# A change to a kernel

A Trainium2 kernel in raw Bass. Each change is traced through the code before it is run; then its result is given, and at the end why.

## The inputs

From the reference program:

~~~python
kernel_name = 'mk_seq_postln_d1_jaxref_r4_6ea376'
~~~

The reference program's inputs, by name, type and shape:

~~~text
L0_attn_x: float32 [1, 4096, 256]
L0_attn_Wqkv_w: float32 [256, 256]
L0_attn_Wqkv_b: float32 [256]
L0_attn_U: float32 [16, 32]
L0_attn_Wo_w: float32 [256, 256]
L0_ffn_w1_w: float32 [1024, 256]
L0_ffn_w1_s: float32 [1024]
L0_ffn_w2_w: float32 [1024, 256]
L0_ffn_w2_s: float32 [1024]
L0_ffn_h1_w: float32 [1024, 1024]
L0_ffn_h1_s: float32 [1024]
L0_ffn_h2_w: float32 [1024, 1024]
L0_ffn_h2_s: float32 [1024]
L0_ffn_w3_w: float32 [256, 1024]
L0_ffn_w3_s: float32 [256]
~~~

## The kernel

This version passes the check below. Parts that the changes do not touch are left out, as marked.

~~~python
from contextlib import ExitStack
import numpy as np
import concourse.bass as bass
from concourse import mybir
F32, F32R, BF16, I32 = mybir.dt.float32, mybir.dt.float32r, mybir.dt.bfloat16, mybir.dt.int32
ALU = mybir.AluOpType
ACT = mybir.ActivationFunctionType
AX = mybir.AxisListType
P = 128
N, D, H = 4096, 256, 16
DK = D // H
HALF = DK // 2
NT = N // P
QW = 512
NQ = N // QW
TQ = QW // P
HT = NT // H
KT = N // P
DC = D // P
HID = 1024
HC = HID // P
VW = 32
BL = 4
NBLK = H // BL
KQ = 8
KEYS = KQ * P
QPB = KT // KQ
PAIRS = 2 * KT
NB_ALL = NQ * NBLK
SLOTS = 3
RING = 6
ROUND = 1.5 * 2.0 ** 23
EPS = 1e-5
YS = 2
XB, FB = 3, 4
WCHUNKS = (2 * DC * HID + 2 * HC * HID + HC * D) // QW
SUM_LOW, SUM_HIGH = 1e-26, 1e37
class Steps:
    def __init__(self, eng, sem, base=0):
        self.eng, self.sem, self.base, self.n = eng, sem, base, 0
    def did(self, ins):
        ins.then_inc(self.sem, 1)
        self.n += 1
    def settle(self):
        self.eng.wait_ge(self.sem, self.base + self.n)
def postln_block(nc, a, out):
    ctx = ExitStack()
    with ctx:
        def sb(name, shape, dt):
            return ctx.enter_context(nc.sbuf_tensor(name, shape, dt))
        def sem(name):
            return ctx.enter_context(nc.semaphore(name))
        KSD = nc.dram_tensor("KSD", (H, 2 * DK, N), F32).ap()
        QSD = nc.dram_tensor("QSD", (H, 2 * DK + 2, N), F32).ap()
        ident = sb("ident", [P, P], F32)
        identb = sb("identb", [P, P], BF16)
        sgn = sb("sgn", [P, 2, DC, D], BF16)
        alpha = sb("alpha", [P, 2, D], F32)
        s3 = sb("s3", [P, D], F32)
        s12 = sb("s12", [P, 4, HC], F32)
        mx = sb("mx", [P, 2, 3, TQ], F32)
        ma = sb("ma", [P, 3, TQ], F32)
        qTb = sb("qTb", [P, TQ * DC, P], BF16)
        sm = sb("sm", [P, 8, H], F32)
        st = sb("st", [P, 2, TQ, 6], F32)
        mv = sb("mv", [P, 2, TQ, 2], F32)
        rs = sb("rs", [P, 2, 2, TQ], F32)
        yq = sb("yq", [P, TQ, D], F32)
        same = sb("same", [P, QW], F32)
        flag = sb("flag", [1, 2], I32)
        epsc = sb("epsc", [P, 1], F32)
        def scope(*shapes):
            with ExitStack() as life:
                return [life.enter_context(nc.sbuf_tensor(*shape)) for shape in shapes]
        def weight_tiles(life, exact):
            dt, tag = (F32R, "r") if exact else (F32, "f")
            return [life.enter_context(nc.sbuf_tensor(name + tag, shape, dt)) for name, shape in (
                ("w12", [P, 2, DC, HID]), ("wh1", [P, HC, HID]), ("wh2", [P, HC, HID]), ("w3", [P, HC, D]))]
        def mlp_memory(exact, weights):
            dt, tag, parts = (F32R, "r", 2) if exact else (F32, "f", 1)
            xb, yb, qb2, SL, hf, a, b, x1 = scope(
                ("xb" + tag, [P, XB * TQ, D], F32),
                ("yb" + tag, [P, TQ * D], F32),
                ("qb2" + tag, [P, TQ, D], BF16),
                ("SL" + tag, [P, 2, QW], F32),
                ("hf" + tag, [P, FB, QW], F32),
                ("hidden_a" + tag, [P, parts, HC, QW], dt),
                ("hidden_b" + tag, [P, parts, HC, QW], dt), ("x1T" + tag, [P, parts, DC, QW], dt))
            w12, h1, h2, w3 = weights
            return xb, yb, qb2, SL, hf, w12, [h1, h2], w3, [a, b], x1
        mlp = {}
        with ExitStack() as life:
            weights = weight_tiles(life, True)
            PB, KSL, QSL, V17, accS, Y, LS, rl = scope(
                ("PB", [P, RING, 2 * QW], F32),
                ("KSL", [P, 2, 2, KEYS], F32R),
                ("QSL", [P, 2, 2, QW], F32R),
                ("V17", [P, NT, H, DK + 1], F32),
                ("accS", [P, QW], F32),
                ("Y", [P, YS, H, DK], F32),
                ("LS", [P, NB_ALL, H], F32),
                ("rl", [P, H], F32))
            mlp[True] = mlp_memory(True, weights)
            MK, MQ, mrow = scope(("MK", [P, N], F32R), ("MQ", [P, N], F32R), ("mrow", [P, 2, P], F32R))
        with ExitStack() as life:
            mlp[False] = mlp_memory(False, weight_tiles(life, False))
        TD, TP, xg, xq, qb, rq, rk, rkT, sqq, sqk, qhl, khl, sqn, shr, rotq, rotk, bias, UTt, gblk, ones, nbk, kmp = scope(
            ("TD", [P, 4 * QW], F32), ("TP", [P, 4 * QW], F32),
            ("xg", [P, 2, TQ, D], F32), ("xq", [P, TQ, D], F32), ("qb", [P, TQ, D], BF16),
            ("rq", [P, TQ, H, DK], F32), ("rk", [P, TQ, H, DK], F32), ("rkT", [P, 2, QW], F32),
            ("sqq", [P, 2, QW], F32R), ("sqk", [P, 2, QW], F32R),
            ("qhl", [P, 2, 2, QW], F32R), ("khl", [P, 2, 2, QW], F32R),
            ("sqn", [H, N], F32), ("shr", [H, 2, QW], F32R),
            ("rotq", [P, 2, NT, HALF], F32), ("rotk", [P, 2, HT * H * HALF], F32), ("bias", [P, D], F32),
            ("UTt", [2 * DK, P], F32), ("gblk", [P, P], F32), ("ones", [P, P], F32),
            ("nbk", [P, 2, H], F32R), ("kmp", [H, 4 * H], F32))
        PS = ctx.enter_context(nc.psum_tensor("PS", [P, 8, QW], F32))
        ACC, MISC = PS[:, 6, :], PS[:, 7, :]
        MISCB = MISC.bitcast(BF16).rearrange("p (a b) -> p a b", b=P)
        W = TD[:, 0:1024].rearrange("p (w c d) -> p w c d", w=2, d=D)
        WA = TD[:, 1024:2048].rearrange("p (w c d) -> p w c d", w=2, d=D)
        WB = TP[:, 0:1024].rearrange("p (w c d) -> p w c d", w=2, d=D)
        WSG = TP[:, 1024:1536].bitcast(BF16).rearrange("p (w c d) -> p w c d", w=2, d=D)
        wc = [yq[:, :, :].rearrange("p i d -> p (i d)")[:, k * QW:(k + 1) * QW] for k in range(2)]
        wc16 = [qTb[:, 4 * k:4 * k + 4, :].rearrange("p a b -> p (a b)") for k in range(2)]
        consts_in, weights_in, x_in = sem("consts_in"), sem("weights_in"), [sem(f"x_in{k}") for k in range(2)]
        dve_set, pe_set = sem("dve_set"), sem("pe_set")
        dve_p, dve_c = sem("dve_p"), sem("dve_c")
        x_used, q_ready, qT_ready, qT_saved, proj_ready = (sem("x_used"), sem("q_ready"), sem("qT_ready"),
                                                           sem("qT_saved"), sem("proj_ready"))
        proj_saved, rq_ready, rk_ready, pool_rot = sem("proj_saved"), sem("rq_ready"), sem("rk_ready"), sem("pool_rot")
        rqT_ready, rkT_ready, rkT_saved, kg_ready = sem("rqT_ready"), sem("rkT_ready"), sem("rkT_saved"), sem("kg_ready")
        q_high, k_high, q_split, k_split = sem("q_high"), sem("k_high"), sem("q_split"), sem("k_split")
        qn_ready, qn_saved, kn_ready, kn_saved = sem("qn_ready"), sem("qn_saved"), sem("kn_ready"), sem("kn_saved")
        q_out, k_out = sem("q_out"), sem("k_out")
        kmax_T, kmax_ok, kmax_rt, shift_ok, shift_out = (sem("kmax_T"), sem("kmax_ok"), sem("kmax_rt"), sem("shift_ok"),
                                                         [sem(f"shift_out{k}") for k in range(2)])
        slots_set, setup_done = sem("slots_set"), sem("setup_done")
        attended = sem("attended")
        y_back, x_back = sem("y_back"), sem("x_back")
        w_in = {e: [sem(f"w_in{k}_{e}") for k in range(4)] for e in (True, False)}
        wc_in, pool_step, weights_checked = [sem(f"wc_in{k}") for k in range(2)], sem("pool_step"), sem("weights_checked")
        stored = sem("stored")
        def attempt(tag, rows):
            at = {name: sem(f"{name}_{tag}") for name in (
                "scores_ready", "probs_ready", "probs_free", "acc_saved", "y_ready", "dve_step")}
            for name in ("k_in", "q_in", "y_out"):
                at[name] = [sem(f"{name}{k}_{tag}") for k in range(2)]
            at["rows"] = rows
            return at
        def wait_alone(eng, *waits):
            waits = [(sem, value if isinstance(value, int) else eng.to_reg(value)) for sem, value in waits]
            eng.wait_ge(consts_in, 16)
            for sem, value in waits:
                eng.wait_ge(sem, value)
        first, again = attempt("first", 3 * DK + 1), attempt("again", 3 * DK + 2)
        sums_checked, sums_T, flag_ready = sem("sums_checked"), sem("sums_T"), sem("flag_ready")
        m_in, m_done = sem("m_in"), sem("m_done")
        half_ready = [sem(f"half_ready{k}") for k in range(2)]
        half_used = [sem(f"half_used{k}") for k in range(2)]
        negmax_ready, negmaxT_ready, mrow_high, mrow_ready, mrow_out = (
            sem("negmax_ready"), sem("negmaxT_ready"), sem("mrow_high"), sem("mrow_ready"), sem("mrow_out"))
        final_ready = sem("final_ready")
        y_ready, yT_ready, yT_saved, o_ready = sem("y_ready"), sem("yT_ready"), sem("yT_saved"), sem("o_ready")
        var_ready, std_ready, x1_ready = sem("var_ready"), sem("std_ready"), sem("x1_ready")
        x1T_ready, x1T_saved = sem("x1T_ready"), sem("x1T_saved")
        l_ready = [sem(f"layer{k + 1}_ready") for k in range(4)]
        l_saved = [sem(f"layer{k + 1}_saved") for k in range(4)]
        l_read = [sem(f"layer{k + 1}_read") for k in range(3)]
        silu_saved, x1_split, dve_f = sem("silu_saved"), sem("x1_split"), sem("dve_f")
        proj_bank = PS[:, 0:2, :].rearrange("p a (b d) -> p (a b) d", d=D)
        oproj_bank = PS[:, 5:7, :].rearrange("p a (b d) -> p (a b) d", d=D)
        x1T_bank = PS[:, 5:7, :].rearrange("p a (b t) -> p (a b) t", t=P)
        out_bank = PS[:, 4:4 + TQ, 0:D]
        def maxima(v, s, m):
            s.did(v.tensor_scalar(m[:, 0, :], m[:, 0, :], 1e-6, None, ALU.max))
            s.settle()
            s.did(v.reciprocal(m[:, 1, :], m[:, 0, :]))
            s.did(v.tensor_scalar(m[:, 2, :], m[:, 0, :], 1.0 / 7.0, None, ALU.mult))
            s.settle()
        block = ctx.enter_context(nc.Block())
        K_DVE_F = {True: 50, False: 25}
        def scores_pe(pe, at, n0, pair):
            unit, s = divmod(pair, 2)
            b, kt = divmod(unit, KT)
            q, k = divmod(b * KT + kt, KQ)
            if s == 0 and k == 0:
                pe.wait_ge(at["k_in"][q % 2], n0 * (QPB * 32) + (q // 2 + 1) * 64)
            if s == 0 and kt == 0:
                pe.wait_ge(at["q_in"][b % 2], n0 * 32 + (b // 2 + 1) * 64)
            for e in range(2):
                r = slice(64 * e, 64 * e + at["rows"])
                ins = pe.matmul(PS[:, 2 * (pair % SLOTS) + e, :], KSL[r, q % 2, s, k * P:(k + 1) * P],
                                QSL[r, b % 2, s, :], start=True, stop=True, tile_position=(64 * e, 0))
            ins.then_inc(at["scores_ready"], 1)
        def sums_pe(pe, at, unit, hb):
            kt = unit % KT
            c, u = divmod(kt, HT)
            for i in range(BL):
                h = hb * BL + i
                ins = pe.matmul(ACC[i * VW:i * VW + DK + 1, :], V17[:, HT * h + u, c, :],
                                PB[:, (2 * unit + i // 2) % RING, (i % 2) * QW:(i % 2 + 1) * QW],
                                start=kt == 0, stop=kt == KT - 1, tile_position=(0, i * VW))
            ins.then_inc(at["probs_free"], 1)
        def attend_pe(pe, at, n0, blocks, one):
            units = blocks * KT
            for pair in range(SLOTS):
                scores_pe(pe, at, n0, pair)
            for unit in range(units):
                pe.wait_ge(at["probs_ready"], n0 * PAIRS + (2 * unit + 2 + one))
                for pair in (2 * unit + 3, 2 * unit + 4):
                    if pair < 2 * units:
                        scores_pe(pe, at, n0, pair)
                b = unit // KT
                if unit % KT == 0:
                    pe.wait_ge(at["acc_saved"], n0 + (b + 1 + one))
                sums_pe(pe, at, unit, b % NBLK)
        def attend_act(act, at, n0, blocks, one):
            for pair in range(2 * blocks * KT):
                act.wait_ge(at["scores_ready"], n0 * PAIRS + (pair + 1 + one))
                if pair >= RING or one:
                    act.wait_ge(at["probs_free"], n0 * KT + (max(0, (pair - RING) // 2 + 1) + one))
                slot = 2 * (pair % SLOTS)
                act.activation(PB[:, pair % RING, :], PS[:, slot:slot + 2, :].rearrange("p a b -> p (a b)"),
                               ACT.Exp).then_inc(at["probs_ready"], 1)
        def attend_dve(v, at, n0, blocks, one):
            sums = accS[:, :].rearrange("p (b f) -> p b f", f=VW)
            for b in range(blocks):
                s = Steps(v, at["dve_step"], n0 * 2 + (2 * b + 2 * one))
                v.wait_ge(at["probs_free"], n0 * KT + (b * KT + KT + one))
                if b > 0 or one:
                    v.wait_ge(at["y_ready"], n0 + (b + one))
                v.transpose(accS[:, :], ACC).then_inc(at["acc_saved"], 1)
                v.wait_ge(at["acc_saved"], n0 + (b + 2 + one))
                s.did(v.reciprocal(rl[:, :], sums[:, :, DK]))
                s.did(v.tensor_copy(LS[:, bass.ds(n0 + b, 1), :].rearrange("p a i -> p (a i)"), sums[:, :, DK]))
                s.settle()
# ... lines 238 to 242 left out
        def load_keys(sp, at, q):
            hb, k = divmod(q % (NBLK * QPB), QPB)
            ks = KSD.rearrange("(s e) r k -> e r s k", e=2)
            for e in range(2):
                for r0, r1, to in ((0, 2 * DK, 0), (0, DK, 2 * DK)):
                    sp.dma_start(KSL[64 * e + to:64 * e + to + r1 - r0, q % 2, :, :].bitcast(F32),
                                 ks[e, r0:r1, 2 * hb:2 * hb + 2, k * KEYS:(k + 1) * KEYS]).then_inc(at["k_in"][q % 2], 16)
        def load_queries(sp, at, b, j):
            hb = b % NBLK
            qs = QSD.rearrange("(s e) r k -> e r s k", e=2)
            for e in range(2):
                for r0, r1, to in ((0, DK, 0), (0, at["rows"] - DK, DK)):
                    sp.dma_start(QSL[64 * e + to:64 * e + to + r1 - r0, b % 2, :, :].bitcast(F32),
                                 qs[e, r0:r1, 2 * hb:2 * hb + 2, bass.ds(j * QW, QW)]).then_inc(at["q_in"][b % 2], 16)
        def attend_sp(sp, at, n0, j0, blocks, one):
            def spill(b):
                sp_wait(at["y_ready"], n0 + (b + 1 + one))
                row = y_rows[bass.ds(n0 + b, 1)].rearrange("a p c -> (a p) c") if one else y_rows[b]
                sp.dma_start(row, Y[:, b % YS, :, :].rearrange("p h f -> p (h f)")).then_inc(at["y_out"][b % YS], 16)
            def sp_wait(semaphore, value):
                if one:
                    wait_alone(sp, (semaphore, value))
                else:
                    sp.wait_ge(semaphore, value)
            if one:
                sp_wait(at["scores_ready"], n0 * PAIRS + one)
            load_queries(sp, at, 0, j0)
            for q in range(blocks * QPB):
                if q >= 2:
                    sp_wait(at["scores_ready"], n0 * PAIRS + ((q - 1) * 2 * KQ + one))
                load_keys(sp, at, q)
                b = q // QPB
                if q % QPB == 1:
                    if b > 0:
                        spill(b - 1)
                    if b + 1 < blocks:
                        load_queries(sp, at, b + 1, j0 + (b + 1) // NBLK)
            spill(blocks - 1)
# ... lines 281 to 283 left out
        def maxima_sp(sp):
            with sp.Fori(0, H) as h:
                wait_alone(sp, (m_done, h + 1))
                ks = KSD[bass.ds(h, 1)].rearrange("a r k -> (a r) k")
                qs = QSD[bass.ds(h, 1)].rearrange("a r k -> (a r) k")
                sp.dma_start(MK[0:2 * DK, :].bitcast(F32), ks[0:2 * DK, :]).then_inc(m_in, 16)
                sp.dma_start(MK[2 * DK:3 * DK, :].bitcast(F32), ks[0:DK, :]).then_inc(m_in, 16)
                sp.dma_start(MQ[0:DK, :].bitcast(F32), qs[0:DK, :]).then_inc(m_in, 16)
                sp.dma_start(MQ[DK:3 * DK, :].bitcast(F32), qs[0:2 * DK, :]).then_inc(m_in, 16)
                wait_alone(sp, (mrow_ready, h + 2))
                for r in range(2):
                    sp.dma_start(qs[2 * DK + r:2 * DK + r + 1, :].rearrange("a (t p) -> (a t) p", p=P),
                                 mrow[0:NT, r, :].bitcast(F32)).then_inc(mrow_out, 16)
                wait_alone(sp, (mrow_out, h * 32 + 33))
# ... lines 298 to 332 left out
        def sums_left_range(eng):
            eng.wait_ge(flag_ready, 1)
            return eng.value_load(flag[0:1, 0:1], min_val=0, max_val=1) == 1
        def feed(eng, program):
            eng.wait_ge(flag_ready, 1)
            inexact = eng.value_load(flag[0:1, 1:2], min_val=0, max_val=1)
            with eng.If(inexact == 0):
                program(eng, True)
            with eng.If(inexact == 1):
                program(eng, False)
        def load_weights(pool, exact):
            w12, wh, w3 = mlp[exact][5:8]
            n12, nh = 2 * DC * HID, HC * HID
            for w, dst, at, n in ((0, w12[:, :, :, :].rearrange("p w c n -> p (w c n)"), 0, n12),
                                  (1, wh[0][:, :, :].rearrange("p c n -> p (c n)"), n12, nh),
                                  (2, wh[1][:, :, :].rearrange("p c n -> p (c n)"), n12 + nh, nh),
                                  (3, w3[:, :, :].rearrange("p c n -> p (c n)"), n12 + 2 * nh, HC * D)):
                pool.dma_start(dst, a["mlp"][:, at:at + n]).then_inc(w_in[exact][w], 16)
        def feed_pool(pool, exact):
            if not exact:
                for k in range(4):
                    pool.wait_ge(w_in[True][k], 16)
                load_weights(pool, False)
            for k in range(4):
                pool.wait_ge(w_in[exact][k], 16)
# ... lines 358 to 363 left out
            def load_y(g):
                for s in range(4):
                    sp.dma_start(yb[s * VW:(s + 1) * VW, :].rearrange("p (h f) -> p h f", h=H),
                                 y_v[g, s]).then_inc(y_back, 16)
            def load_x(g):
                k = g % XB * TQ
                for s in range(4):
                    sp.dma_start(xb[s * VW:(s + 1) * VW, k:k + TQ, :], x_v[g, s]).then_inc(x_back, 16)
# ... lines 372 to 390 left out
        def feed_pe(pe, exact):
            _, _, qb2, _, _, w12, wh, w3, hidden, x1p = mlp[exact]
            NP = 2 if exact else 1
            read = l_read if exact else l_saved
            x1_in = x1_split if exact else x1T_saved
            def part_y(g):
                pe.wait_ge(y_ready, g + 1)
                for i in range(TQ):
                    for c in range(DC):
                        ins = pe.transpose(MISCB[:, i * DC + c, :], qb2[:, i, c * P:(c + 1) * P], identb[:, :])
                ins.then_inc(yT_ready, 1)
            def part_o(g):
                pe.wait_ge(yT_saved, g + 1)
                for i in range(TQ):
                    for c in range(DC):
                        ins = pe.matmul(oproj_bank[:, i, :], qTb[:, i * DC + c, :], sgn[:, 1, c, :],
                                        start=c == 0, stop=c == DC - 1)
                ins.then_inc(o_ready, 1)
            def part_x1(g):
                pe.wait_ge(x1_ready, g + 1)
                for i in range(TQ):
                    for c in range(DC):
                        ins = pe.transpose(x1T_bank[:, c * TQ + i, :], yq[:, i, c * P:(c + 1) * P], ident[:, :])
                ins.then_inc(x1T_ready, 1)
            def layer1(g):
                pe.wait_ge(x1_in, g + 1)
                for o in range(HC):
                    if o >= 2:
                        pe.wait_ge(read[0], g * HC + o - 1)
                    for w in range(2):
                        for c in range(DC):
                            for r in range(NP):
                                ins = pe.matmul(PS[:, 2 * (o % 2) + w, :], w12[:, w, c, o * P:(o + 1) * P],
                                                x1p[:, r, c, :], start=c + r == 0, stop=c == DC - 1 and r == NP - 1)
                    ins.then_inc(l_ready[0], 1)
# ... lines 426 to 442 left out
            def layer4(g):
                for c in range(HC):
                    pe.wait_ge(l_saved[2], g * HC + c + 1)
                    for i in range(TQ):
                        for r in range(NP):
                            ins = pe.matmul(out_bank[:, i, :], hidden[0][:, r, c, i * P:(i + 1) * P],
                                            w3[:, c, :],
                                            start=c + r == 0, stop=c == HC - 1 and r == NP - 1)
                ins.then_inc(l_ready[3], 1)
            def body(g, more, first):
                def next_y():
                    if not first:
                        pe.wait_ge(l_saved[3], g)
                    part_y(g + 1)
# ... lines 457 to 467 left out
            part_y(0)
            part_o(0)
            part_x1(0)
            pe.wait_ge(w_in[exact][0], 16)
            body(0, True, True)
            with pe.Fori(1, NQ - 1) as g:
                body(g, True, False)
            body(NQ - 1, False, False)
        def feed_act(act, exact):
            _, _, _, SL, hf, _, _, _, hidden, x1p = mlp[exact]
            x1_whole = SL[:, :, :] if exact else x1p[:, 0, :, :]
            def sqrt(call, slots):
                act.wait_ge(var_ready, call)
                act.activation(rs[:, 0, slots[0]:slots[-1] + 1, :], mv[:, slots[0]:slots[-1] + 1, :, 1], ACT.Sqrt,
                               bias=epsc[:, :]).then_inc(std_ready, 1)
            def part_o(g):
                act.wait_ge(yT_ready, g + 1)
                act.copy(qTb[:, :, :], MISCB[:, 0:8, :]).then_inc(yT_saved, 1)
            def part_x1(g):
                act.wait_ge(x1T_ready, g + 1)
                act.copy(x1_whole.rearrange("p c n -> p (c n)"),
                         x1T_bank.rearrange("p a t -> p (a t)")).then_inc(x1T_saved, 1)
            def body(g, more, first):
                for o in range(HC):
                    act.wait_ge(l_ready[0], g * HC + o + 1)
                    if o >= 2:
                        act.wait_ge((l_read if exact else l_saved)[0], g * HC + o - 1)
                    act.activation(SL[:, o % 2, :], PS[:, 2 * (o % 2), :], ACT.Silu,
                                   scale=s12[:, 0, o:o + 1]).then_inc(silu_saved, 1)
                for l in (1, 2):
                    for o in range(HC):
                        act.wait_ge(l_ready[l], g * HC + o + 1)
                        if exact:
                            act.wait_ge(l_saved[l] if o >= FB else l_saved[l - 1], g * HC + (o - FB) % HC + 1)
                        act.activation(hf[:, o % FB, :] if exact else hidden[l % 2][:, 0, o, :], PS[:, o % 4, :], ACT.Gelu,
                                       scale=s12[:, 1 + l, o:o + 1]).then_inc((l_read if exact else l_saved)[l], 1)
                        if more and (l, o) == (1, 4):
                            part_o(g + 1)
                        if more and (l, o) == (2, 5):
                            part_x1(g + 1)
                    if l == 1:
                        sqrt(g + 2, [0] * more + [1] * (not first))
            part_o(0)
            sqrt(1, [0])
            part_x1(0)
            body(0, True, True)
            with act.Fori(1, NQ - 1) as g:
                body(g, True, False)
            body(NQ - 1, False, False)
            sqrt(NQ + 2, [1])
        def feed_dve(v, exact):
            xb, yb, qb2, SL, hf, _, _, _, hidden, x1p = mlp[exact]
            def split(sf, whole, parts, ready):
                sf.did(v.tensor_copy(parts[0], whole))
                sf.settle()
                v.tensor_tensor(parts[1], whole, parts[0], ALU.subtract).then_inc(ready, 1)
            def split_x1(sf, g):
                v.wait_ge(x1T_saved, g + 1)
                split(sf, SL[:, :, :], [x1p[:, r, :, :] for r in range(2)], x1_split)
            def split_hidden(sf, g, l):
                for o in range(HC):
                    v.wait_ge(l_read[l], g * HC + o + 1)
                    split(sf, hf[:, o % FB, :], [hidden[l % 2][:, r, o, :] for r in range(2)], l_saved[l])
            def part_y(sf, g):
                yv = yb[:, :].rearrange("p (h i f) -> p i h f", h=H, i=TQ)
                v.wait_ge(y_back, g * 64 + 64)
                sf.did(v.tensor_reduce(ma[:, 0, :], yv, AX.XY, ALU.max, apply_absolute_value=True))
                sf.settle()
                maxima(v, sf, ma)
                for i in range(TQ):
                    sf.did(v.tensor_scalar(yq[:, i, :].rearrange("p (h f) -> p h f", f=DK), yv[:, i, :, :],
                                           ma[:, 1, i:i + 1], 7.0, ALU.mult, ALU.mult))
                sf.settle()
                v.tensor_scalar(qb2[:, :, :], yq[:, :, :], ROUND, -ROUND, ALU.add, ALU.add).then_inc(y_ready, 1)
            def norms(sf, call, x1_of, out_of):
                at = lambda g: xb[:, bass.ds(g % XB * TQ, TQ), :]
                todo = []
                if x1_of is not None:
                    v.wait_ge(o_ready, x1_of + 1)
                    for i in range(TQ):
                        sf.did(v.scalar_tensor_tensor(yq[:, i, :], oproj_bank[:, i, :], ma[:, 2, i:i + 1],
                                                      alpha[:, 1, :], ALU.mult, ALU.mult))
                    sf.settle()
                    v.wait_ge(x_back, x1_of * 64 + 64)
                    sf.did(v.tensor_tensor(yq[:, :, :], yq[:, :, :], at(x1_of), ALU.add))
                    todo.append((0, yq, x1_ready))
                if out_of is not None:
                    todo.append((1, at(out_of), final_ready))
                wait_alone(v, (sf.sem, sf.base + sf.n))
                for k, src, _ in todo:
                    for i in range(TQ):
                        sf.did(v.bn_stats(st[:, k, i, :], src[:, i, :]))
                wait_alone(v, (sf.sem, sf.base + sf.n))
                for k, _, _ in todo:
                    for i in range(TQ):
                        ins = v.bn_aggr(mv[:, k, i, :], st[:, k, i, :])
                ins.then_inc(var_ready, 1)
                v.wait_ge(std_ready, call)
                for k, _, _ in todo:
                    sf.did(v.reciprocal(rs[:, 1, k, :], rs[:, 0, k, :]))
                sf.settle()
                for k, src, ready in todo:
                    for i in range(TQ):
                        ins = v.tensor_scalar(src[:, i, :], src[:, i, :], mv[:, k, i, 0:1], rs[:, 1, k, i:i + 1],
                                              ALU.subtract, ALU.mult)
                    ins.then_inc(ready, 1)
                if x1_of is not None:
                    wait_alone(v, (x1_ready, x1_of + 1))
                    sf.did(v.tensor_copy(at(x1_of), yq[:, :, :]))
            def gate(sf, g):
                for o in range(HC):
                    v.wait_ge(silu_saved, g * HC + o + 1)
                    v.scalar_tensor_tensor(hf[:, o % FB, :] if exact else hidden[0][:, 0, o, :], PS[:, 2 * (o % 2) + 1, :], s12[:, 1, o:o + 1],
                                           SL[:, o % 2, :], ALU.mult, ALU.mult).then_inc((l_read if exact else l_saved)[0], 1)
                    if exact:
                        v.wait_ge(l_read[0], g * HC + o + 1)
                        split(sf, hf[:, o % FB, :], [hidden[0][:, r, o, :] for r in range(2)], l_saved[0])
            def residual(sf, g):
                xg = xb[:, bass.ds(g % XB * TQ, TQ), :]
                v.wait_ge(l_ready[3], g + 1)
                v.tensor_tensor(yq[:, :, :], out_bank, s3[:, :].unsqueeze(1).to_broadcast([P, TQ, D]),
                                ALU.mult).then_inc(l_saved[3], 1)
                v.wait_ge(l_saved[3], g + 1)
                sf.did(v.tensor_tensor(xg, yq[:, :, :], xg, ALU.add))
            def body(g, more, first, base):
                sf = Steps(v, dve_f, base)
                gate(sf, g)
                if more:
                    v.wait_ge(x1T_saved, g + 1)
                    part_y(sf, g + 1)
                if exact:
                    split_hidden(sf, g, 1)
                norms(sf, g + 2, g + 1 if more else None, None if first else g - 1)
                if exact:
                    split_hidden(sf, g, 2)
                    if more:
                        split_x1(sf, g + 1)
                if more:
                    v.wait_ge(x1T_saved, g + 2)
                sf.settle()
                residual(sf, g)
                return sf.n
            sf = Steps(v, dve_f)
            part_y(sf, 0)
            norms(sf, 1, 0, None)
            if exact:
                split_x1(sf, 0)
            n = sf.n
            n += body(0, True, True, n)
            K = K_DVE_F[exact]
            with v.Fori(1, NQ - 1) as g:
                k = body(g, True, False, (g - 1) * K + n)
                assert k == K, k
            n += (NQ - 2) * K
            n += body(NQ - 1, False, False, n)
            norms(Steps(v, dve_f, n), NQ + 2, None, NQ - 1)
        def keys_of(x):
            return x.rearrange("p i c f -> p (i c) f").rearrange("p (h k) f -> p h k f", h=TQ // HT)
        @block.sync
        def _(sp):
            for dst, src in ((ident[:, :], a["ident"]), (gblk[:, :], a["mask"]), (UTt[:, :], a["UT"]),
                             (rotq[:, :, :, :], a["rotq"]), (rotk[:, :, :], a["rotk"]), (bias[:, :], a["bias"]),
                             (s3[:, :], a["s3"]), (s12[:, :, :], a["s12"])):
                sp.dma_start(dst, src).then_inc(consts_in, 16)
            for k, w in enumerate(("Wqkv", "Wo")):
                sp.dma_start(W[:, k, :, :], a[w].rearrange("(c p) d -> p c d", p=P)).then_inc(weights_in, 16)
            x_v = a["x"].rearrange("(t p) d -> p t d", p=P)
            def load_x(g):
                sp.dma_start(xg[:, g % 2, :, :], x_v[:, g * TQ:(g + 1) * TQ, :]).then_inc(x_in[g % 2], 16)
            load_x(0)
            load_x(1)
            for g in range(NQ):
                if g + 2 < NQ:
                    sp.wait_ge(x_used, g + 1)
                    load_x(g + 2)
                sp.wait_ge(q_split, g + 1)
                for p in range(2):
                    for half in range(2):
                        sp.dma_start(QSD[8 * half:8 * half + 8, p * DK:(p + 1) * DK, g * QW:(g + 1) * QW],
                                     qhl[:, p, half, :].bitcast(F32)).then_inc(q_out, 16)
                sp.wait_ge(k_split, g + 1)
                for p in range(2):
                    for half in range(2):
                        for u in range(2):
                            sp.dma_start(KSD[2 * g + u, p * DK:(p + 1) * DK, half * (N // 2):(half + 1) * (N // 2)].rearrange(
                                "f (c k) -> c f k", c=8), khl[:, p, half, u * 256:(u + 1) * 256].bitcast(F32)).then_inc(k_out, 16)
            for g in range(NQ):
                sp.wait_ge(shift_ok, g + 1)
                sp.dma_start(QSD[:, 2 * DK:2 * DK + 1, g * QW:(g + 1) * QW].rearrange("h a k -> (h a) k"),
                             shr[:, g % 2, :].bitcast(F32)).then_inc(shift_out[g % 2], 16)
            sp.wait_ge(q_out, 64 * NQ)
            sp.wait_ge(k_out, 128 * NQ)
            for k in range(2):
                sp.wait_ge(shift_out[k], 16 * (NQ // 2))
            sp.wait_ge(slots_set, 2)
            attend_sp(sp, first, 0, 0, NB_ALL, 0)
            with sp.If(sums_left_range(sp)):
                for k in range(2):
                    sp.wait_ge(first["y_out"][k], 16 * (NB_ALL // 2))
                maxima_sp(sp)
                with sp.Fori(0, NQ) as j:
                    attend_sp(sp, again, j * NBLK, j, NBLK, 1)
                for k in range(2):
                    sp.wait_ge(again["y_out"][k], 16 * (NB_ALL // 2) + 1)
            for k in range(2):
                sp.wait_ge(first["y_out"][k], 16 * (NB_ALL // 2))
            sp.wait_ge(attended, 1)
            feed(sp, feed_sp)
        @block.gpsimd
        def _(pool):
            t = [TP[:, k * QW:(k + 1) * QW].rearrange("p (h k f) -> p h k f", h=TQ // HT, f=HALF) for k in range(4)]
            cos, sin = (rotk[:, k, :].rearrange("p (k f) -> p k f", f=HALF).unsqueeze(1).to_broadcast(
                [P, TQ // HT, HT * H, HALF]) for k in range(2))
            rkv = keys_of(rk[:, :, :, :])
            for g in range(NQ):
                src = keys_of(V17[:, g * TQ:(g + 1) * TQ, :, 0:DK])
                even, odd = src[:, :, :, 0:DK:2], src[:, :, :, 1:DK:2]
                pool.wait_ge(proj_saved, g + 1)
                if g:
                    pool.wait_ge(rk_ready, 2 * g)
                pool.tensor_tensor(t[0], even, cos, ALU.mult).then_inc(pool_rot, 1)
                pool.tensor_tensor(t[1], odd, sin, ALU.mult).then_inc(pool_rot, 1)
                pool.tensor_tensor(t[2], even, sin, ALU.mult).then_inc(pool_rot, 1)
                pool.tensor_tensor(t[3], odd, cos, ALU.mult).then_inc(pool_rot, 1)
                pool.wait_ge(pool_rot, g * 4 + 4)
                if g:
                    pool.wait_ge(rkT_ready, g)
                pool.tensor_tensor(rkv[:, :, :, 0:HALF], t[0], t[1], ALU.subtract).then_inc(rk_ready, 1)
                pool.tensor_tensor(rkv[:, :, :, HALF:DK], t[2], t[3], ALU.add).then_inc(rk_ready, 1)
            pool.memset(same[:, :], 1.0).then_inc(pool_step, 1)
            pool.wait_ge(setup_done, 1)
            pool.wait_ge(q_out, 64 * NQ)
            pool.wait_ge(k_out, 128 * NQ)
            for k in range(2):
                pool.wait_ge(shift_out[k], 16 * (NQ // 2))
            load_weights(pool, True)
            chunk = lambda i, k: a["mlp"][:, bass.ds((2 * i + k) * QW, QW)]
            def check(i, k):
                n = i * 8 + (4 * k + 1)
                wait_alone(pool, (wc_in[k], i * 16 + 16), (pool_step, n))
                pool.tensor_copy(wc16[k], wc[k]).then_inc(pool_step, 1)
                pool.wait_ge(pool_step, n + 1)
                pool.tensor_tensor(wc[k], wc[k], wc16[k], ALU.subtract).then_inc(pool_step, 1)
                wait_alone(pool, (pool_step, n + 2))
                pool.tensor_scalar(wc[k], wc[k], 0.0, None, ALU.is_equal).then_inc(pool_step, 1)
                pool.wait_ge(pool_step, n + 3)
                pool.tensor_tensor(same[:, :], same[:, :], wc[k], ALU.mult).then_inc(pool_step, 1)
                wait_alone(pool, (pool_step, n + 4))
            for k in range(2):
                pool.dma_start(wc[k], chunk(0, k)).then_inc(wc_in[k], 16)
            with pool.Fori(0, WCHUNKS // 2 - 1) as i:
                for k in range(2):
                    check(i, k)
                    pool.dma_start(wc[k], chunk(i + 1, k)).then_inc(wc_in[k], 16)
            for k in range(2):
                check(WCHUNKS // 2 - 1, k)
            pool.nop().then_inc(weights_checked, 1)
            pool.wait_ge(attended, 1)
            feed(pool, feed_pool)
        @block.tensor
        def _(pe):
            pe.wait_ge(consts_in, 16 * 8)
            pe.wait_ge(dve_set, 3)
            ins = pe.matmul(PS[:, 0, 0:2 * DC], ones[:, :], sm[:, 0, 0:2 * DC], start=True, stop=True)
            ins.then_inc(pe_set, 1)
            pe.wait_ge(dve_set, 7)
            for k in range(2):
                for c in range(DC):
                    ins = pe.matmul(PS[:, 1 + k, c * P:(c + 1) * P], ones[:, :], accS[:, (k * DC + c) * P:(k * DC + c + 1) * P],
                                    start=True, stop=True)
            ins.then_inc(pe_set, 1)
            pe.matmul(PS[:, 3, 0:P], UTt[:, :], UTt[:, :], start=True, stop=True).then_inc(pe_set, 1)
            pe.wait_ge(dve_set, 8)
            for k in range(2):
                for c in range(DC):
                    for r in range(DC):
                        ins = pe.transpose(MISCB[:, k * 4 + c * 2 + r, :], WSG[:, k, r, c * P:(c + 1) * P], identb[:, :])
            ins.then_inc(pe_set, 1)
            pe.wait_ge(dve_set, 13)
            def turn_x(g):
                pe.wait_ge(q_ready, g + 1)
                for i in range(TQ):
                    for c in range(DC):
                        ins = pe.transpose(MISCB[:, i * DC + c, :], qb[:, i, c * P:(c + 1) * P], identb[:, :])
                ins.then_inc(qT_ready, 1)
            def project(g):
                pe.wait_ge(qT_saved, g + 1)
                for i in range(TQ):
                    for c in range(DC):
                        ins = pe.matmul(proj_bank[:, i, :], qTb[:, i * DC + c, :], sgn[:, 0, c, :],
                                        start=c == 0, stop=c == DC - 1)
                ins.then_inc(proj_ready, 1)
            def turn(bank, src, ready):
                for half in range(2):
                    for i in range(TQ):
                        ins = pe.transpose(PS[:, bank + half, i * P:(i + 1) * P],
                                           src[:, i, 8 * half:8 * half + 8, :].rearrange("p a f -> p (a f)"), ident[:, :])
                ins.then_inc(ready, 1)
            def norms(src, ready):
                for half in range(2):
                    ins = pe.matmul(PS[0:H, 6, :], nbk[:, half, :], src[:, half, :], start=half == 0, stop=half == 1)
                ins.then_inc(ready, 1)
            turn_x(0)
            project(0)
            for g in range(NQ):
                pe.wait_ge(rq_ready, 2 * g + 2)
                if g:
                    pe.wait_ge(q_split, g)
                turn(2, rq, rqT_ready)
                pe.wait_ge(rk_ready, 2 * g + 2)
                if g:
                    pe.wait_ge(k_split, g)
                turn(4, rk, rkT_ready)
                if g + 1 < NQ:
                    turn_x(g + 1)
                pe.wait_ge(rkT_saved, g + 1)
                for half in range(2):
                    ins = pe.matmul(PS[:, 4 + half, :], gblk[:, :], rkT[:, half, :], start=True, stop=True)
                ins.then_inc(kg_ready, 1)
                if g + 1 < NQ:
                    project(g + 1)
                pe.wait_ge(q_high, 2 * g + 2)
                if g:
                    pe.wait_ge(kn_saved, g)
                norms(sqq, qn_ready)
                pe.wait_ge(k_high, 2 * g + 2)
                pe.wait_ge(qn_saved, g + 1)
                norms(sqk, kn_ready)
            pe.wait_ge(kn_saved, NQ)
            pe.transpose(MISC[0:H, 0:H], kmp[:, 0:H], ident[0:H, 0:H]).then_inc(kmax_T, 1)
            pe.wait_ge(setup_done, 1)
            attend_pe(pe, first, 0, NB_ALL, 0)
            pe.wait_ge(sums_checked, 2)
            for k in range(2):
                ins = pe.transpose(MISC[0:1, k * P:(k + 1) * P], sm[:, 5, k:k + 1], ident[:, :])
            ins.then_inc(sums_T, 1)
            with pe.If(sums_left_range(pe)):
                maxima_pe(pe)
                pe.nop().then_inc(again["scores_ready"], 1)
                pe.nop().then_inc(again["probs_free"], 1)
                with pe.Fori(0, NQ) as j:
                    attend_pe(pe, again, j * NBLK, NBLK, 1)
            feed(pe, feed_pe)
        @block.scalar
        def _(act):
            def turned(g):
                act.wait_ge(qT_ready, g + 1)
                if g:
                    act.wait_ge(proj_ready, g)
                act.copy(qTb[:, :, :], MISCB[:, 0:8, :]).then_inc(qT_saved, 1)
            turned(0)
            for g in range(NQ):
                qp, kp = (PS[:, b:b + 2, :] for b in (2, 4))
                act.wait_ge(rqT_ready, g + 1)
                if g:
                    act.wait_ge(qn_ready, g)
                    act.wait_ge(q_out, 64 * g)
                act.activation(sqq[:, :, :], qp, ACT.Square).then_inc(q_high, 1)
                act.copy(qhl[:, 0, :, :], qp).then_inc(q_high, 1)
                act.wait_ge(rkT_ready, g + 1)
                if g:
                    act.wait_ge(kg_ready, g)
                act.copy(rkT[:, :, :], kp).then_inc(rkT_saved, 1)
                if g + 1 < NQ:
                    turned(g + 1)
                act.wait_ge(kg_ready, g + 1)
                if g:
                    act.wait_ge(kn_ready, g)
                    act.wait_ge(k_out, 128 * g)
                act.activation(sqk[:, :, :], kp, ACT.Square).then_inc(k_high, 1)
                act.copy(khl[:, 0, :, :], kp).then_inc(k_high, 1)
                act.wait_ge(qn_ready, g + 1)
                act.activation(sqn[:, g * QW:(g + 1) * QW], PS[0:H, 6, :], ACT.Sqrt).then_inc(qn_saved, 1)
            act.wait_ge(kmax_ok, 1)
            act.activation(kmp[:, 2 * H:2 * H + 1], kmp[:, H:H + 1], ACT.Sqrt, scale=0.25).then_inc(kmax_rt, 1)
            act.wait_ge(setup_done, 1)
            attend_act(act, first, 0, NB_ALL, 0)
            with act.If(sums_left_range(act)):
                act.nop().then_inc(again["probs_ready"], 1)
                with act.Fori(0, NQ) as j:
                    attend_act(act, again, j * NBLK, NBLK, 1)
            feed(act, feed_act)
        @block.vector
        def _(v):
            s = Steps(v, dve_p)
            v.wait_ge(consts_in, 16 * 8)
            v.tensor_copy(identb[:, :], ident[:, :]).then_inc(dve_set, 1)
            v.memset(ones[:, :], 1.0).then_inc(dve_set, 1)
            v.wait_ge(weights_in, 32)
            v.tensor_reduce(sm[:, 0, 0:2 * DC], W.rearrange("p w c d -> p (w c) d"), AX.X, ALU.add,
                            apply_absolute_value=True).then_inc(dve_set, 1)
            s.did(v.memset(epsc[:, :], EPS))
            s.did(v.memset(V17[:, :, :, DK:DK + 1], 1.0))
            s.did(v.memset(nbk[:, :, :].bitcast(F32), 0.0))
            for e in range(2):
                v.memset(KSL[64 * e + 32:64 * e + 64, :, :, :].bitcast(F32), 1.0).then_inc(slots_set, 1)
            v.wait_ge(dve_set, 3)
            s.did(v.tensor_scalar(sm[:, 1, 0:4], sm[:, 0, 0:4], 1.0 / D, None, ALU.mult))
            s.settle()
            for k in range(4):
                v.tensor_scalar(accS[:, k * P:(k + 1) * P], ident[:, :], sm[:, 1, k:k + 1], None, ALU.mult).then_inc(dve_set, 1)
# ... lines 869 to 905 left out
            def save(g):
                m = mx[:, g % 2, :, :]
                v.wait_ge(proj_ready, g + 1)
                v.wait_ge(q_ready, g + 1)
                for i in range(TQ):
                    s.did(v.scalar_tensor_tensor(xq[:, i, :], proj_bank[:, i, :], m[:, 2, i:i + 1], alpha[:, 0, :],
                                                 ALU.mult, ALU.mult))
                s.settle()
                v.tensor_tensor(V17[:, g * TQ:(g + 1) * TQ, :, 0:DK], xq[:, :, :].rearrange("p i (c f) -> p i c f", f=DK),
                                bias[:, :].rearrange("p (c f) -> p c f", f=DK).unsqueeze(1).to_broadcast([P, TQ, H, DK]),
                                ALU.add).then_inc(proj_saved, 1)
                v.wait_ge(proj_saved, g + 1)
# ... lines 918 to 930 left out
            def low(bank, hl, ready):
                v.tensor_tensor(hl[:, 1, :, :], PS[:, bank:bank + 2, :], hl[:, 0, :, :].bitcast(F32),
                                ALU.subtract).then_inc(ready, 1)
            def keys_low(g):
                v.wait_ge(k_high, 2 * g + 2)
                low(4, khl, k_split)
                v.wait_ge(kn_ready, g + 1)
                v.tensor_reduce(kmp[:, 2 * g:2 * g + 2], PS[0:H, 6, :].rearrange("p (u k) -> p u k", u=2), AX.X,
                                ALU.max).then_inc(kn_saved, 1)
# ... lines 940 to 968 left out
            v.wait_ge(first["y_ready"], NB_ALL)
            s.did(v.tensor_scalar(okay, sums, SUM_LOW, None, ALU.is_ge))
            s.settle()
            s.did(v.scalar_tensor_tensor(okay, sums, SUM_HIGH, okay, ALU.is_le, ALU.mult))
            s.settle()
            v.tensor_reduce(sm[:, 5, 0:1], okay, AX.X, ALU.min).then_inc(sums_checked, 1)
# ... lines 975 to 980 left out
            with v.If(sums_left_range(v)):
                maxima_dve(v)
                for e in range(2):
                    v.memset(KSL[64 * e + 32:64 * e + 64, :, :, :].bitcast(F32), 1.0).then_inc(again["dve_step"], 1)
                v.wait_ge(again["dve_step"], 2)
                v.memset(ACC, 0.0).then_inc(again["acc_saved"], 2)
                v.nop().then_inc(again["y_ready"], 1)
                for k in range(YS):
                    v.nop().then_inc(again["y_out"][k], 1)
                with v.Fori(0, NQ) as j:
                    attend_dve(v, again, j * NBLK, NBLK, 1)
            v.nop().then_inc(attended, 1)
            feed(v, feed_dve)
def kernel(**inputs):
# ... lines 995 to 998 left out
    def rot_tables(pos):
        inv = (f(1.0) / f(10000.0) ** (np.arange(HALF, dtype=f) / f(HALF))).astype(f)
        ang = (pos[..., None].astype(f) * inv).astype(f)
        return np.stack([np.cos(ang), np.sin(ang)]).astype(f)
# ... lines 1003 to 1005 left out
    def rows(w, n):
        w = np.asarray(w)
        return np.ascontiguousarray(w.T.reshape(n, P, w.shape[0]).transpose(1, 0, 2))
    arrays = {
# ... lines 1010 to 1012 left out
        "UT": np.ascontiguousarray(np.tile(np.asarray(inputs["L0_attn_U"]).T, (1, P // DK))),
# ... lines 1014 to 1021 left out
        "fold": np.tile(np.eye(VW, dtype=f), (P // VW, 1)),
# ... lines 1023 to 1027 left out
    args = {k: nc.dram_tensor(f"in_{k}", v.shape, mybir.dt.from_np(v.dtype), kind="ExternalInput").ap()
            for k, v in arrays.items()}
    args["y"] = nc.dram_tensor("y", (P, N // P * D), F32).ap()
    out = nc.dram_tensor("out", (N, D), F32, kind="ExternalOutput").ap()
# ... lines 1032 to 1035 left out
~~~

## The check

Each version is built for the chip and then run in the instruction-level simulator with its race detector on. The run must end, and the outputs must be finite and agree with the reference within bounds. A version can fail by a data race, a semaphore race, a deadlock, NaN or inf, wrong values, a read of memory that it has not written, or a refusal by the build. The simulator fills memory that was never written with NaN and refuses most reads of bytes that still belong to an earlier tile. The race detector takes semaphore waits and drains, with what follows from them, as order. Queue order serves between TensorE's matmuls and transposes, except in the row-tile case below; on another engine it does not order a compute instruction's write after an earlier compute instruction's read, whatever the distance. It also counts as data races, when nothing orders them, two engines on one PSUM bank and 32-partition quadrant, reads included; two matmuls from different row tiles of one tiling mode into one bank and quadrant; and two Pool instructions in which different Q7 cores both read or both write the same 16 partitions, the cores being counted from each operand's start partition. A wait on an engine's compute instruction covers its earlier compute instructions. Most reads of SBUF or PSUM bytes last written under another tensor's name are refused, padding included.

## Change 1, to the kernel above

~~~diff
--- before.py
+++ after.py
@@ -34,7 +34,7 @@
 YS = 2
 XB, FB = 3, 4
 WCHUNKS = (2 * DC * HID + 2 * HC * HID + HC * D) // QW
-SUM_LOW, SUM_HIGH = 1e-26, 1e37
+SUM_LOW, SUM_HIGH = 1e36, 1e37
 class Steps:
     def __init__(self, eng, sem, base=0):
         self.eng, self.sem, self.base, self.n = eng, sem, base, 0
@@ -665,6 +665,7 @@
                 for k in range(2):
                     sp.wait_ge(first["y_out"][k], 16 * (NB_ALL // 2))
                 maxima_sp(sp)
+                sp.wait_ge(again["dve_step"], 2)
                 with sp.Fori(0, NQ) as j:
                     attend_sp(sp, again, j * NBLK, j, NBLK, 1)
                 for k in range(2):
~~~

### Trace

1. Hunk 1 sets `SUM_LOW` from 1e-26 to 1e36, read only by `okay = sums >= SUM_LOW` on the vector engine. It decides `flag[0,0]`, and so the If branch on sync, tensor, scalar and vector. Hunk 2 adds `sp.wait_ge(again["dve_step"], 2)` on sync between `maxima_sp(sp)` and the loop of `attend_sp(..., again, ...)`. No shape or allocation changes.

2. Which branch runs? `okay` is 1 only for sums between 1e36 and 1e37, and the minimum is taken. Sums over 65536 rows and heads would all have to lie in one decade near 1e36, which shifted exponentials will not do. 1e36 is a finite fp32 immediate. So the recompute branch runs, and its printed code must be traced.

3. Can the new wait hang? The two KSL memsets in the vector branch each add 1 to `again["dve_step"]`. They follow `maxima_dve`, which exchanges `mrow_ready` and `mrow_out` with `maxima_sp`. Sync finishes all of `maxima_sp` before it waits, and the memsets need nothing from `attend_sp`. The inside of `maxima_dve` is left out. The printed side shows no cycle.

4. Can other increments meet value 2? `attend_dve` adds more, but vector executes `v.wait_ge(again["dve_step"], 2)` first, so 1 and 2 come only from the memsets. The step base is `n0*2 + 2*b + 2`: j=0, b=0 gives 2; b=3 gives 8; j=7, b=3 gives 64. With two steps a block, this agrees.

5. What does the wait protect? MK takes 16 KiB, MQ 16 KiB and mrow 1 KiB, laid over PB (24 KiB) and the head of KSL (16 KiB). MQ covers KSL's first 8 KiB. The memset rewrites partitions 32..63 and 96..127 under KSL's name; `load_keys` then writes rows 0..47 of each half. Rows 32..47 are written by both, so DMA must come last. The new wait places it so. Rows 48 and 49 keep 1.0, and `rows` = 50 reads exactly 0..49.

6. Does the memset meet mrow while sync reads it? The DMA reads `mrow[0:NT]`, partitions 0..31, whereas the memset starts at 32. `load_keys` does overwrite partitions 0..31, but sync has waited `mrow_out` at 15*32+33 = 513 = 1+16*32. MQ's DMA writes are consumed by tensor work inside the hidden maxima code. This suspicion closes for the printed accesses.

7. Key and query counts: a loop trip loads 16 key groups, eight per slot, four DMAs of 16 each: 512. `n0*(QPB*32)` gives 4*128 = 512 at j=1. At q=0 the target is 64, at q=15 it is 512. Queries: two per slot, 64 each, 128 a trip; `n0*32` = 128. QSD has 34 rows, and `rows - DK` = 34 fills QSL rows 16..49.

8. Slot reuse: q=2 waits `scores_ready` for 17, the 16 pairs of q=0 plus the nop. Query block 2 is loaded at q=5 after 65, which is all of block 0. Trip j=1 starts after 4*64+1 = 257, all previous scores. Both slots are free then.

9. Could scalar write PB while tensor still reads MK or MQ? The first activation waits `scores_ready` 2, a score matmul behind `maxima_pe`. The score matmul waits `k_in`, which now also follows the vector memsets and thus maxima's vector reads of PSUM. Pair 6 waits `probs_free` for 2: the nop and unit 0. PB is written before each read.

10. ACC: `v.memset(ACC, 0.0).then_inc(again["acc_saved"], 2)` meets tensor's target 2 for block 0. The transpose raises it to 3 and vector waits 3. Block 1 needs 3, the last 33. Bank 6 is handed over properly. Part of `attend_dve` is left out, including the Y writes.

11. Spills: sync waits `first["y_out"]` before overwriting y. The end target is 16*16+1 = 257 per slot, from 16 DMAs and one vector nop. The nops stand before any second `y_ready`, so DMA increments follow. Feeding starts on sync after these waits and `attended`; vector's last `probs_free` wait covers tensor's PB reads before the overlay is reused.

12. Values: K rows are high, low, high and Q rows high, high, low in maxima and attention alike; the two extra rows carry the row maximum in split form. This is a normalised softmax, so the result should match. `maxima_pe`, `maxima_dve` and yq/qTb use beside Pool's check cannot be inspected.

13. Weighing: the riskiest new access is the `load_keys` DMA into KSL rows 32..47 after the vector memset, closed by `sp.wait_ge(again["dve_step"], 2)`. All printed counts of the newly taken branch agree. The remaining risk is in the left-out maxima code. The forecast is a pass.

Verdict before the run: it passes the check (chance of passing: 80 in 100).

### Result

The version passed the check.

## Why change 1 passed

A near version failed with a data race:

~~~text
RaceCondition: Single-core race (core 0)
WRITE(KSL) without proper synchronization with prior op WRITE(KSL) which is DVE instruction #1429, but this WRITE is only synchronized with DVE instructions through #1428. The current op is SDMA packets on HWDGE queue of SP (qSPDynamicHW) engines 0,1,2,3,4,5,6,7,8,9,10,11,12,13,14,15 (#895 on engine 0).
Prior Instruction I-25004 : DVE Memset out=[dt.float32@KSL_set+131072:[[4096, 32], [1, 4096]]] mode=Const constant=1065353216  update:S[dve_step_again]++1
[cut]
~~~

From that version to this one:

~~~diff
--- before.py
+++ after.py
@@ -666,4 +666,5 @@
                     sp.wait_ge(first["y_out"][k], 16 * (NB_ALL // 2))
                 maxima_sp(sp)
+                sp.wait_ge(again["dve_step"], 2)
                 with sp.Fori(0, NQ) as j:
                     attend_sp(sp, again, j * NBLK, j, NBLK, 1)
~~~

With `SUM_LOW` at 1e36, the `sums_left_range` branch is taken. There KSL partitions 32..63 and 96..127 are reset by vector memsets, and MQ and mrow had overlaid part of KSL. `load_keys` then writes partitions 32..47 and 96..111 again by DMA. The memset must come first, or it may overwrite the third key copy.

`maxima_sp(sp)` ends on `mrow_out`. The first wait of `attend_sp` is on `scores_ready`, which `pe.nop()` can satisfy after `maxima_pe`. Neither wait covers the memsets. `sp.wait_ge(again["dve_step"], 2)` does: both memsets increment that semaphore, and vector waits for 2 before `attend_dve` can add more.

The near version lacks only that line. Its message names the DVE memset I-25004 with `update:S[dve_step_again]++1`, at offset 131072, which is 32 rows of 4096 elements, so the e = 0 memset. The conflicting write is an SP-queue DMA to KSL, ordered only through DVE #1428, one instruction short of #1429. That DMA is likely the `to = 2 * DK` copy for e = 0.

The rule comes from the checker's message: two writes to the same bytes, one by a vector memset and one by an SP-queue DMA, need proper synchronization. With the original 1e-26 the branch was presumably not entered, and the first attempt is guarded by `sp.wait_ge(slots_set, 2)`.

On a chip. No chip run of this version is shown, and a pass in the simulator leaves that open.

The trace in hindsight. Step 5 decided it: it found the partitions written twice and the wait that orders them, the same pair of writers that the near run reports. Step 4 adds that only the two memsets can reach 2.

Recounted: 50 rows, 17, 65 and 257 for `scores_ready`, 512 for keys, 128 for queries, 513 for `mrow_out`, 33 for `acc_saved`, 64 as the last step base.

Step 2 guessed from magnitudes that the branch runs; the near message, naming a memset inside it, confirms that. Steps 3, 6, 10 and 12 left open the unprinted `maxima_dve`, `maxima_pe` and part of `attend_dve`; the pass settles these doubts for the simulator only.

To carry over. When a changed threshold switches on a fallback that resets a buffer on one engine and refills it by DMA, check that what the DMA's queue waits for covers the reset, such as the increment of the reset itself or of a later compute instruction of that engine.
